# A change to a kernel

A Trainium2 kernel in raw Bass. Each change is traced through the code before it is run; then its result is given, and at the end why.

## The inputs

From the reference program:

~~~python
kernel_name = 'mk_vit_tower_d2_tok_img768_r4_58d432'
~~~

The reference program's inputs, by name, type and shape:

~~~text
x: float32 [64, 3, 224, 224]
L0_tok_W: float32 [192, 768]
L0_tok_b: float32 [192]
L0_attn_ln_w: float32 [192]
L0_attn_w_comp: float32 [192, 128]
L0_attn_w_qkv: float32 [128, 576]
L0_attn_w_reso: float32 [128, 48]
L0_attn_qn_w: float32 [16]
L0_attn_kn_w: float32 [16]
L0_attn_w_outgate: float32 [128, 192]
L0_attn_head_decay: float32 [12]
L0_attn_temperature: float32 [1]
L0_attn_w_proj: float32 [192, 192]
L0_attn_memn_w: float32 [192]
L0_attn_ffn_ln_w: float32 [192]
L0_attn_w1: float32 [192, 512]
L0_attn_w2: float32 [192, 512]
L0_attn_w3: float32 [512, 192]
L0_ffn_ln1_g: float32 [192]
L0_ffn_ln1_b: float32 [192]
L0_ffn_W1: float32 [768, 192]
L0_ffn_b1: float32 [768]
L0_ffn_ln2_g: float32 [768]
L0_ffn_ln2_b: float32 [768]
L0_ffn_W2: float32 [192, 768]
L0_ffn_b2: float32 [192]
L0_ffn_sparsity: float32 []
L1_attn_Wq: float32 [192, 192]
L1_attn_bq: float32 [192]
L1_attn_Wk: float32 [192, 192]
L1_attn_bk: float32 [192]
L1_attn_Wv: float32 [192, 192]
L1_attn_bv: float32 [192]
L1_attn_Wout: float32 [192, 192]
L1_attn_bout: float32 [192]
L1_ffn_w1: float32 [768, 192]
L1_ffn_b1: float32 [768]
L1_ffn_alpha_w1: float32 [768]
L1_ffn_alpha_a1: float32 [192]
L1_ffn_w2: float32 [192, 768]
L1_ffn_b2: float32 [192]
L1_ffn_alpha_w2: float32 [192]
L1_ffn_alpha_a2: float32 [768]
~~~

## The kernel

This version passes the check below. Parts that the changes do not touch are left out, as marked.

~~~python
from contextlib import ExitStack
import numpy as np
import concourse.bass as bass
from concourse import mybir
F32 = mybir.dt.float32
BF16 = mybir.dt.bfloat16
I32 = mybir.dt.int32
ALU = mybir.AluOpType
ACT = mybir.ActivationFunctionType
X = mybir.AxisListType.X
IMAGES, CHANNELS, SIDE, GRID = 64, 3, 224, 14
PATCH = SIDE // GRID
TOKENS = GRID * GRID
D = 192
KT = 2
KP = D // KT
PIX = CHANNELS * PATCH * PATCH
PIX_T = PIX // 128
H, DH = 12, 16
CH = TOKENS // 2
# ... lines 21 to 23 left out
HID = 768
HJ = HID // 128
HG = H // 4
EPS_LN, EPS_RMS = 1e-5, 1e-6
ROUND = 1.5 * 2.0 ** 23
QN, QP = -8.0, 7.0
N_W = D * HID
TILES = IMAGES * TOKENS // 128
COUPLES = TILES // 2
FC = 128
FLAT = 2 * FC
FLATS = IMAGES * TOKENS // FLAT
ROW = 4 * DH + 2 * H + 1
SEARCHED = 32
def reuse(eng, done, n, bufs=2):
    if isinstance(n, int) and n <= bufs:
        return
    eng.wait_ge(done, n - bufs)
def landed(n, buf, dmas=1):
    return (n + (1 - buf)) * (8 * dmas)
class Steps:
    def __init__(self, sem):
        self.sem, self.count = sem, 0
    def begin(self, eng):
        eng.sem_clear(self.sem)
        self.count = 0
    def mark(self, ins):
        self.count += 1
        ins.then_inc(self.sem, 1)
    def wait(self, eng):
        eng.wait_ge(self.sem, self.count)
    def link(self, eng, ins):
        self.mark(ins)
        self.wait(eng)
def pipeline(eng, items, stages, body):
    first = stages + 1
    end = items - (items - first) % 2
    def peeled(step):
        body(*[(step - k + 1, (step - k) % 2) if 0 <= step - k < items else None for k in range(stages)])
    for step in range(first):
        peeled(step)
    with eng.Fori(first, end - 1, 2) as it:
        for u in range(2):
            body(*[(eng.snap(it + (u - k + 1)), (first + u - k) % 2) for k in range(stages)])
    for step in range(end, items + stages - 1):
        peeled(step)
# ... lines 70 to 87 left out
def of_parity(items, p):
    return (items + 1 - p) // 2
# ... lines 90 to 92 left out
        image, at = first // TOKENS, first % TOKENS
# ... lines 94 to 98 left out
        image, at, n = runs[i]
        runs[i:i + 1] = [(image, at, n // 2), (image, at + n // 2, n - n // 2)]
    return runs
def build(nc, t, out, phases=4):
# ... lines 103 to 105 left out
    def psum(name):
        return ctx.enter_context(nc.psum_tensor(name, [128, 512], F32))
    with ctx:
        bank = [psum(f"bank{i}") for i in range(8)]
        scratch = [nc.dram_tensor(f"residual_{i}", (IMAGES, TOKENS, D), F32, kind="Internal").ap()
                   for i in range(3)]
        dst = scratch[:phases - 1] + [out]
        stored = [[sem(f"residual_{p}_stored_{i}") for i in range(2)] for p in "ABCD"]
        quant = Quantile(nc, ctx, sem)
# ... lines 115 to 124 left out
class Quantile:
    def __init__(self, nc, ctx, sem):
        def sb(name, shape, dt=F32):
            return ctx.enter_context(nc.sbuf_tensor(name, shape, dt))
        self.absw = sb("abs_w", [128, 2, N_W // 128])
        self.below = sb("below", [128, 2, N_W // 128], BF16)
        self.found = sb("found_bits", [128, 2], I32)
# ... lines 132 to 135 left out
        self.rank = sb("rank", [128, 4])
        self.ones = sb("ones", [128, 128])
        self.counted = sem("quantile_counted")
        self.summed = sem("quantile_summed")
        self.kept = sem("quantile_bit_kept")
def phase_a(nc, t, dst, bank, sem, stored, quant):
    with ExitStack() as ctx:
        def sb(name, shape, dt=F32):
            return ctx.enter_context(nc.sbuf_tensor("a_" + name, shape, dt))
        def s(name):
            return sem("a_" + name)
        C, N2 = 2, FLAT
        ident = sb("ident", [128, 128])
# ... lines 149 to 157 left out
        row = sb("row", [CH, C, ROW])
# ... lines 159 to 175 left out
        power = sb("power", [128, 2 * H])
        eps = sb("eps", [128, 4, 2 * H])
        pixels = sb("pixels", [128, 2, PIX_T, N2])
        h = sb("h", [FC, 2, C, D])
        stats = sb("stats", [FC, C, 6])
        mv = sb("mv", [FC, 2, C, 2])
# ... lines 182 to 226 left out
        h_new = sb("h_new", [FC, 2, C, D])
        def two_chunks(b):
            return b[:, 0:2 * D].rearrange("p (c d) -> p c d", c=C)
        tok_p, wp_p, down_p = two_chunks(bank[0]), two_chunks(bank[0]), two_chunks(bank[6])
# ... lines 231 to 238 left out
        constants = s("constants_loaded")
        prepped = s("constants_prepared")
# ... lines 241 to 243 left out
        mv_ready = s("ln_stats")
# ... lines 245 to 291 left out
        down_done = s("down_done")
        hn_ready = s("h_new_ready")
# ... lines 294 to 298 left out
        prep_p = s("prepare_on_gpsimd")
        prep_v = s("prepare_on_vector")
# ... lines 301 to 310 left out
        loads = [
            (ident[:], t["ident"]), (w_tok[:], t["w_tok"]), (b_tok[:], t["tok_b"].partition_broadcast(FC)),
            (w_comp[:], t["w_comp"]), (w_lat[:], t["w_lat"]), (w_proj[:], t["w_proj"]),
            (w_gu[:], t["w_gu"]), (w_down[:], t["w_down"]),
            (col[:, 0, :], t["ln_w"].rearrange("(k p) -> p k", p=KP)),
            (col[:, 1, :], t["memn_w"].rearrange("(k p) -> p k", p=KP)),
# ... lines 317 to 333 left out
            def body(s0, s1, s2, s3, s4):
                if s0:
                    n, p = s0
                    reuse(sp, tok_done, n)
                    to = 0
                    for image, at, count in image_runs((n - 1) * FLAT, FLAT, 3):
                        sp.dma_start(pixels[:, p, :, to:to + count], t["pixels"][image][:, :, at:at + count])\
                            .then_inc(pixels_in[p], 16)
                        to += count
                if s1:
                    n, p = s1
                    if n == 1:
                        sp.wait_ge(row_ready, 1)
                        sp.wait_ge(prep_p, 13)
                        for r in range(2):
                            sp.dma_start(row_table[r].rearrange("(c p) x -> p c x", c=C), row[:]).then_inc(row_stored, 16)
                        sp.wait_ge(row_stored, 32)
                    reuse(sp, o_ready, n)
                    reuse(sp, vf_ready, n)
                    for c in range(C):
                        at = ((n - 1) * FLAT + c * FC) % TOKENS
                        sp.dma_start(rows_in[:, p, c, :], window[at:at + FC]).then_inc(rows_loaded[p], 16)
                        sp.dma_start(at_query[:, p, c, :], line[:, at:at + FC]).then_inc(rows_loaded[p], 16)
                if s4:
                    n, p = s4
                    sp.wait_ge(hn_ready, n)
                    sp.dma_start(flat_out[n - 1], h_new[:, p]).then_inc(stored[p], 16)
# ... lines 361 to 730 left out
        def _(dve):
            ts, tt, stt = nc.vector.tensor_scalar, nc.vector.tensor_tensor, nc.vector.scalar_tensor_tensor
            done = [0]
            def prep(ins):
                done[0] += 1
                ins.then_inc(prep_v, 1)
                dve.wait_ge(prep_v, done[0])
# ... lines 738 to 778 left out
            rank = quant.rank
# ... lines 780 to 803 left out
            def body(s0, s1, s2, s3, early):
# ... lines 805 to 850 left out
                if s1:
# ... lines 852 to 863 left out
                    r, half = qk_r[:, 0, :], qk_r[:, 1, :]
# ... lines 865 to 875 left out
                if s1:
                    steps_v.wait(dve)
                    for step in range(3):
# ... lines 879 to 884 left out
                        steps_v.wait(dve)
# ... lines 886 to 902 left out
                if s2:
# ... lines 904 to 906 left out
                    of = [slice(c * H, c * H + H) for c in range(C)]
# ... lines 908 to 917 left out
                if s1:
                    n, p = s1
                    for c in range(C):
                        dve.wait_ge(qks_ready, (n - 1) * 2 + c + 1)
                        dve.wait_ge(qkc_ready, (n - 1) * 2 + c + 1)
                        stt(qk_x[:, c], qk_c[:, c], 1.0, qk_s[:, c], ALU.add, ALU.add).then_inc(rope_ready, 1)
                if s3:
                    gated_ffn(s3[0], 2)
                if s1:
                    n, p = s1
                    for c in range(C):
                        dve.wait_ge(exp_ready, (n - 1) * 2 + c + 1)
                        stt(qk_f[:, p, c, :, 0:DH], qk_e[:, c], 1.0, qk_x[:, c], ALU.min, ALU.max).then_inc(qkf_ready, 1)
                if s3:
                    gated_ffn(s3[0], 3)
                if s2:
# ... lines 934 to 937 left out
                    for c in range(C):
                        last = stt(attn[:, c, :], wp_p[:, c, :], o_r[:, c:c + 1], out_gate[:, p, c, :],
# ... lines 940 to 944 left out
                if s3 and early:
                    dve.wait_ge(quant.summed, s3[0])
                    link(ts(quant.keep[:], sum_p, quant.rank[:, 1:2], None, ALU.is_le))
                    link(tt(quant.keep[:], quant.keep[:], quant.bit[:], ALU.mult))
                    tt(quant.found[:], quant.found[:], quant.keep[:], ALU.bitwise_or).then_inc(quant.kept, 1)
                    link(ts(quant.bit[:], quant.bit[:], 1, None, ALU.logical_shift_right))
                if s3:
                    n, p = s3
                    dve.wait_ge(down_done, n)
                    dve.wait_ge(hx_ready, n)
                    if not (isinstance(n, int) and n <= 2):
                        dve.wait_ge(stored[p], landed(n - 2, p))
                    tt(h_new[:, p], down_p, h_x1[:, p], ALU.add).then_inc(hn_ready, 1)
            pipeline_in_two(dve, FLATS, 4, SEARCHED + 3, body)
def phase_b(nc, t, src, dst, bank, sem, arrived, stored, quant):
    with ExitStack() as ctx:
        def sb(name, shape, dt=F32):
# ... lines 962 to 1045 stand in the diff
        @block.sync
        def _(sp):
            with nc.allow_non_contiguous_dma(reason="small vectors by row"):
                for to, of in loads:
# ... lines 1050 to 1165 stand in the diff
                    link(tt(R[1], R[1], var, ALU.mult))
# ... lines 1167 to 1273 stand in the diff
            return ctx.enter_context(nc.sbuf_tensor("c_" + name, shape, dt))
        def s(name):
            return sem("c_" + name)
        S = IMAGES
        B = 2
        PAIRS = H // 2
        N2 = 256
        ident = sb("ident", [128, 128])
        w_q = sb("w_q", [KP, KT, HG, 128])
        w_k = sb("w_k", [KP, KT, HG, 128])
        w_v = sb("w_v", [KP, KT, 2, D // 2])
        w_out = sb("w_out", [KP, KT, D])
        b_qk = sb("b_qk", [128, 2, HG])
        b_v = sb("b_v", [128, B, D // 2])
        b_out = sb("b_out", [128, D])
        power = sb("power", [128, 2])
        eps = sb("eps", [128, 2])
        h_in = sb("h_in", [128, 2, D])
        h_res = sb("h_res", [128, 2, D])
        stats = sb("stats", [128, 6])
        mv = sb("mv", [128, 2, 2])
        r = sb("r", [128, 2])
        y = sb("y", [128, D])
        y_t = sb("y_t", [KP, 2, KT, 128])
# ... lines 1298 to 1310 left out
        w1 = sb("w1", [KP, KT, HID])
        w2 = sb("w2", [128, HJ, D])
# ... lines 1313 to 1321 left out
        b2 = sb("b2", [128, D])
# ... lines 1323 to 1335 left out
        h_new = sb("h_new", [128, 2, 2, D])
        at_p = bank[3][:KP, 256:256 + KT * 128].rearrange("p (k n) -> p k n", k=KT)
        yt_p = bank[0][:KP, 0:KT * 128].rearrange("p (k n) -> p k n", k=KT)
        xt_p = bank[0][:, :].bitcast(BF16)[:KP, 0:KT * N2].rearrange("p (k n) -> p k n", k=KT)
        q_p, k_p = bank[1][:, 0:HG * 128], bank[2][:, 0:HG * 128]
        up_p = [bank[6], bank[1], bank[2]]
        pt_p = [bank[4][:, 0:3 * 128], bank[5][:, 0:3 * 128]]
        down_p = bank[7][:, 0:2 * D].rearrange("p (c d) -> p c d", c=2)
# ... lines 1344 to 1346 left out
        constants = s("constants_loaded")
        f_constants = s("ffn_constants_loaded")
        prepped = s("prepared")
        v_preset = s("v_preset")
        h_loaded = [s(f"h_loaded_{i}") for i in range(2)]
        res_loaded = [s(f"h_loaded_again_{i}") for i in range(2)]
        front_v = Steps(s("ln_steps_on_vector"))
        mv_ready = s("ln_stats")
        steps_p = Steps(s("ln_steps_on_gpsimd"))
        r_ready = s("ln_scale")
        y_ready = s("y_ready")
        yt_done = s("y_transposed")
        yt_copied = s("y_t_ready")
# ... lines 1360 to 1377 left out
        hb_ready = s("h_plus_bias")
        mid_ready = s("h_between_ready")
        prep_v = Steps(s("ffn_prepare_on_vector"))
        prep_p = Steps(s("ffn_prepare_on_gpsimd"))
# ... lines 1382 to 1392 left out
        up_done = s("up_done")
        gelu_ready = s("gelu_ready")
# ... lines 1395 to 1397 left out
        down_done = s("down_done")
        o_ready = s("down_scaled")
        hn_ready = s("h_new_ready")
        loads = [
            (ident[:], t["ident"]), (w_q[:], t["w_q"]), (w_k[:], t["w_k"]), (w_v[:], t["w_v"]),
            (w_out[:], t["w_out"]), (b_qk[:, 0, :], t["b_q"]), (b_qk[:, 1, :], t["b_k"]),
            (b_out[:], t["b_out"].partition_broadcast(128)),
        ] + [(b_v[64 * o_:64 * o_ + 64, b, :], t["b_v"][o_].partition_broadcast(64)) for o_ in range(2) for b in range(B)]
        f_loads = [
            (w1[:], t["l1_w1"]), (w2[:], t["l1_w2"]),
            (alpha_w1[:], t["alpha_w1"].partition_broadcast(KP)),
            (alpha_w2[:], t["alpha_w2"].partition_broadcast(128)),
            (alpha_a1[:], t["alpha_a1"].partition_broadcast(128)),
            (alpha_a2[:], t["alpha_a2"].partition_broadcast(128)),
            (cols[:, 0, :], t["alpha_w1"].rearrange("(j p) -> p j", p=128)),
            (cols[:, 1, :], t["l1_b1"].rearrange("(j p) -> p j", p=128)),
            (b2[:], t["l1_b2"].partition_broadcast(128)),
        ]
        block = ctx.enter_context(nc.Block())
        def rows_of(dram, n, b):
            return dram.rearrange("i (t b) d -> t b i d", b=B)[n - 1, b]
        def tiles(couples, i):
            def tile(at):
                c = couples[-(at // 2)]
                return (2 * c[0] - 1 + at % 2, at % 2) if c else None
            return [tile(i - k) for k in range(5)]
        @block.sync
        def _(sp):
            with nc.allow_non_contiguous_dma(reason="small vectors by row"):
# ... lines 1427 to 1433 stand in the diff
                    if s0:
                        n, p = s0
                        reuse(sp, y_ready, n)
                        for b in range(B):
                            sp.dma_start(h_in[64 * b:64 * b + 64, p], rows_of(src, n, b)).then_inc(h_loaded[p], 16)
                        if isinstance(n, int) and n == 2:
                            with nc.allow_non_contiguous_dma(reason="small vectors by row"):
                                for to, of in f_loads:
                                    sp.dma_start(to, of).then_inc(f_constants, 16)
                    if s3:
                        n, p = s3
                        reuse(sp, hb_ready, n)
                        for b in range(B):
                            sp.dma_start(h_res[64 * b:64 * b + 64, p], rows_of(src, n, b)).then_inc(res_loaded[p], 16)
                if d[5]:
                    n, p = d[5]
                    sp.wait_ge(hn_ready, n)
                    for c in range(2):
                        for b in range(B):
                            sp.dma_start(rows_of(dst, 2 * n - 1 + c, b), h_new[64 * b:64 * b + 64, p, c])\
                                .then_inc(stored[p], 16)
            pipeline(sp, COUPLES, 6, body)
            for p in range(2):
                sp.wait_ge(stored[p], 64 * of_parity(COUPLES, p))
        @block.tensor
        def _(pe):
            pe.wait_ge(constants, 16 * len(loads))
            pe.wait_ge(prepped, 1)
            pe.wait_ge(v_preset, 2)
            def project_v(n, p, o):
                for b in range(B):
                    for k in range(KT):
                        last = pe.matmul(v_p[64 * o:64 * o + 64, b * 96:(b + 1) * 96],
                                         y_t[:, p, k, 64 * b:64 * b + 64], w_v[:, k, o, :],
# ... lines 1468 to 1475 left out
            def up(two):
                for j in (2 * two, 2 * two + 1):
                    for k in range(KT):
                        last = pe.matmul(up_p[two][:, j % 2 * N2:(j % 2 + 1) * N2], q1[:, k, j * 128:(j + 1) * 128],
                                         xq_t[:, k, :], start=(k == 0), stop=(k == KT - 1))
                last.then_inc(up_done, 1)
            def body(*d):
                for i in range(2):
                    s0, s1, s2, s3, s4 = tiles(d, i)
                    if s2:
# ... lines 1486 to 1489 left out
                        for j in range(4):
                            rws = slice(32 * j, 32 * j + 32)
                            if i == 0 and j == 2 and d[4]:
                                pe.wait_ge(gelu_ready, (d[4][0] - 1) * HJ + 2)
# ... lines 1494 to 1532 left out
                    if s3:
# ... lines 1534 to 1537 left out
                        for half in range(2):
                            for j in range(3):
                                pair = half * 3 + j
# ... lines 1541 to 1603 left out
        def _(act):
            def body(*d):
                for i in range(2):
                    s0, s1, s2, s3, s4 = tiles(d, i)
# ... lines 1608 to 1611 left out
                    if s1:
# ... lines 1613 to 1616 left out
                        for g_ in range(HG):
                            last = nc.scalar.activation(q_t[:, p, g_, :], q_p[:, g_ * 128:(g_ + 1) * 128], ACT.Identity,
                                                        bias=b_qk[:, 0, g_:g_ + 1], scale=DH ** -0.5)
# ... lines 1620 to 1639 left out
                    if i == 1 and d[3]:
# ... lines 1641 to 1648 left out
                        for j in range(HJ):
                            if j % 2 == 0:
                                act.wait_ge(up_done, (n - 1) * 3 + j // 2 + 1)
                            nc.scalar.activation(g[:, p, j, :], up_p[j // 2][:, j % 2 * N2:(j % 2 + 1) * N2], ACT.Gelu,
                                                 bias=cols[:, 1, j:j + 1], scale=cols[:, 0, j:j + 1]).then_inc(gelu_ready, 1)
# ... lines 1654 to 1728 left out
                def prep(ins):
                    prep_v.link(dve, ins)
# ... lines 1731 to 1874 left out
    at = "L0_attn_"
# ... lines 1876 to 1913 left out
~~~

## The check

Each version is built for the chip and then run in the instruction-level simulator with its race detector on. The run must end, and the outputs must be finite and agree with the reference within bounds. A version can fail by a data race, a semaphore race, a deadlock, NaN or inf, wrong values, a read of memory that it has not written, or a refusal by the build. The simulator fills memory that was never written with NaN and refuses most reads of bytes that still belong to an earlier tile. The race detector takes semaphore waits and drains, with what follows from them, as order. Queue order serves between TensorE's matmuls and transposes, except in the row-tile case below; on another engine it does not order a compute instruction's write after an earlier compute instruction's read, whatever the distance. It also counts as data races, when nothing orders them, two engines on one PSUM bank and 32-partition quadrant, reads included; two matmuls from different row tiles of one tiling mode into one bank and quadrant; and two Pool instructions in which different Q7 cores both read or both write the same 16 partitions, the cores being counted from each operand's start partition. A wait on an engine's compute instruction covers its earlier compute instructions. Most reads of SBUF or PSUM bytes last written under another tensor's name are refused, padding included.

## Change 1, to the kernel above

~~~diff
--- before.py
+++ after.py
@@ -962,84 +962,96 @@
             return ctx.enter_context(nc.sbuf_tensor("b_" + name, shape, dt))
         def s(name):
             return sem("b_" + name)
-        HALF = HID // 2
+        N2 = 256
         ident = sb("ident", [128, 128])
         w1 = sb("w1", [KP, KT, HID])
         w2 = sb("w2", [128, HJ, D])
+        w2_c = sb("w2_centred", [128, HJ, D + 1])
         w1_low = sb("w1_low", [KP, KT, HID])
         w2_low = sb("w2_low", [128, HJ, D])
         gb1 = sb("gb1", [KP, 2, KT])
         gb2 = sb("gb2", [128, 2, HJ])
-        b1 = sb("b1", [128, HID])
+        b1 = sb("b1", [128, HJ])
         b2 = sb("b2", [128, D])
-        beta1 = sb("beta1", [KP, KT, 128])
         beta2 = sb("beta2", [128, HJ, 128])
-        power = sb("power", [128, 1])
-        eps = sb("eps", [128, 1])
+        power = sb("power", [128, 2])
+        eps = sb("eps", [128, 2])
         masked = sb("masked", [128, 2, N_W // 128])
         per = sb("per_partition", [128, 4])
         least = sb("least", [128, 4])
         th = sb("thresholds", [128, 8])
         scale = sb("scale", [128, 2])
-        h_in = sb("h_in", [128, 2, D])
-        stats = sb("stats", [128, 6])
-        mv = sb("mv", [128, 2, 2])
-        r = sb("r", [128, 2, 4])
+        h_in = sb("h_in", [128, 2, 2, D])
+        h_res = sb("h_res", [128, 2, 2, D])
+        stats = sb("stats", [128, 2, 2, 6])
+        mv = sb("mv", [128, 2, 2, 2])
+        r = sb("r", [128, 2, 4, 2])
         y = sb("y", [128, 2, D])
-        y_t = sb("y_t", [KP, 2, KT, 128])
+        y_t = sb("y_t", [KP, 2, KT, N2])
+        gelu = sb("gelu", [128, 2, HJ, N2])
+        squares = sb("squares", [128, HJ, N2])
+        square_sum = sb("square_sum", [128, N2])
+        mean2 = sb("mean2", [128, 2, 2])
+        var2 = sb("var2", [128, 2])
+        r2 = sb("r2", [128, 2])
         h_b2 = sb("h_b2", [128, 2, D])
-        z = sb("z", [128, HID])
-        gelu = sb("gelu", [128, 2, HID])
-        stats2 = sb("stats2", [128, 2, 6])
-        mv2 = sb("mv2", [128, 2, 2])
-        r2 = sb("r2", [128, 2, 1])
-        gn = sb("gn", [128, 2, HID])
-        g_t = sb("g_t", [128, HJ, 128])
-        h_new = sb("h_new", [128, 2, D])
-        yt_p = bank[0][:KP, 0:KT * 128].rearrange("p (k n) -> p k n", k=KT)
-        up_p = [bank[1][:, 0:HALF], bank[2][:, 0:HALF]]
-        gt_p = [bank[3][:, 0:3 * 128], bank[4][:, 0:3 * 128]]
-        down_p = bank[5][:, 0:D]
+        h_new = sb("h_new", [128, 2, 2, D])
+        yt_p = bank[0][:KP, 0:KT * N2].rearrange("p (k n) -> p k n", k=KT)
+        up_p = [bank[1 + i][:, :].rearrange("p (j n) -> p j n", j=2) for i in range(3)]
+        down_p = [bank[4 + p][:, 0:2 * (D + 1)].rearrange("p (c d) -> p c d", c=2) for p in range(2)]
+        sq_p = [bank[6 + p][:, 0:2] for p in range(2)]
+        counts_p, cols_p, row_p, mean_p = bank[0][:, 0:4], bank[5][:, 0:HJ], bank[6][:, 0:D], bank[7][:, 0:D]
         constants = s("constants_loaded")
+        late_constants = s("late_constants_loaded")
         prep_v = Steps(s("prepare_on_vector"))
+        prep_p = Steps(s("prepare_on_gpsimd"))
         counts_done = s("counts_ready")
         least_done = s("least_per_partition")
         least_all = s("least_of_all")
         summed = s("counts_summed")
-        rows_ready = s("weights_scaled")
-        beta_done = s("bias_rows_projected")
-        prepped = s("prepared")
+        thresholds = s("thresholds_ready")
+        w1_ternary = s("w1_ternary")
+        w2_ternary = s("w2_ternary")
+        rows_of_beta = s("beta2_by_columns")
+        cols_done = s("bias_columns_projected")
+        row_done = s("bias_row_projected")
+        b1_ready = s("b1_ready")
+        w1_ready = s("w1_ready")
+        w2_scaled = s("w2_scaled")
+        means_done = s("w2_column_means")
+        w2_ready = s("w2_and_b2_ready")
         h_loaded = [s(f"h_loaded_{i}") for i in range(2)]
+        res_loaded = [s(f"h_loaded_again_{i}") for i in range(2)]
         front_v = Steps(s("ln1_steps_on_vector"))
-        middle_v = Steps(s("ln2_steps_on_vector"))
+        square_v = Steps(s("square_steps_on_vector"))
+        var_v = Steps(s("ln2_steps_on_vector"))
         mv_ready = s("ln1_stats")
         r_ready = s("ln1_scale")
         y_ready = s("y_ready")
         yt_done = s("y_transposed")
         yt_copied = s("y_t_ready")
         up_done = s("up_done")
-        z_ready = s("z_ready")
         gelu_ready = s("gelu_ready")
-        mv2_ready = s("ln2_stats")
+        squared = s("squares_summed_over_blocks")
+        sq_done = s("squares_summed")
+        var2_ready = s("ln2_variance")
         r2_ready = s("ln2_scale")
-        gn_ready = s("gn_ready")
-        gt_done = s("gn_transposed")
-        gta_copied = s("g_t_first_half")
-        gtb_copied = s("g_t_second_half")
         hb_ready = s("h_plus_b2")
         down_done = s("down_done")
         hn_ready = s("h_new_ready")
         steps_p = Steps(s("ln1_steps_on_gpsimd"))
-        steps_p2 = Steps(s("ln2_steps_on_gpsimd"))
-        src_t = src.rearrange("i n d -> (i n) d").rearrange("(t p) d -> t p d", p=128)
-        dst_t = dst.rearrange("i n d -> (i n) d").rearrange("(t p) d -> t p d", p=128)
+        src_t = src.rearrange("i n d -> (i n) d").rearrange("(t c p) d -> t p c d", p=128, c=2)
+        dst_t = dst.rearrange("i n d -> (i n) d").rearrange("(t c p) d -> t p c d", p=128, c=2)
         loads = [
-            (ident[:], t["ident"]), (w1[:], t["f_w1"]), (w2[:], t["f_w2"]),
+            (w1[:], t["f_w1"]), (ident[:], t["ident"]),
             (gb1[:, 0, :], t["ln1_g"].rearrange("(k p) -> p k", p=KP)),
             (gb1[:, 1, :], t["ln1_b"].rearrange("(k p) -> p k", p=KP)),
+            (b1[:], t["ffn_b1"].rearrange("(j p) -> p j", p=128)),
+        ]
+        late_loads = [
+            (w2[:], t["f_w2"]),
             (gb2[:, 0, :], t["ln2_g"].rearrange("(k p) -> p k", p=128)),
             (gb2[:, 1, :], t["ln2_b"].rearrange("(k p) -> p k", p=128)),
-            (b1[:], t["ffn_b1"].partition_broadcast(128)),
             (b2[:], t["ffn_b2"].partition_broadcast(128)),
         ]
         block = ctx.enter_context(nc.Block())
@@ -1050,116 +1062,157 @@
                     sp.dma_start(to, of).then_inc(constants, 16)
             for p in range(2):
                 sp.wait_ge(arrived[p], 16 * of_parity(FLATS, p))
-            def body(s0, s1, s2, s3, s4):
+            def body(s0, s1, s2, s3, s4, s5):
                 if s0:
                     n, p = s0
                     reuse(sp, y_ready, n)
+                    sp.dma_start(h_in[:, p], src_t[n - 1]).then_inc(h_loaded[p], 16)
+                    if isinstance(n, int) and n == 1:
+                        with nc.allow_non_contiguous_dma(reason="small vectors by row"):
+                            for to, of in late_loads:
+                                sp.dma_start(to, of).then_inc(late_constants, 16)
+                if s3:
+                    n, p = s3
                     reuse(sp, hb_ready, n)
-                    sp.dma_start(h_in[:, p], src_t[n - 1]).then_inc(h_loaded[p], 16)
-                if s4:
-                    n, p = s4
+                    sp.dma_start(h_res[:, p], src_t[n - 1]).then_inc(res_loaded[p], 16)
+                if s5:
+                    n, p = s5
                     sp.wait_ge(hn_ready, n)
                     sp.dma_start(dst_t[n - 1], h_new[:, p]).then_inc(stored[p], 16)
-            pipeline(sp, TILES, 5, body)
+            pipeline(sp, COUPLES, 6, body)
             for p in range(2):
-                sp.wait_ge(stored[p], 8 * TILES)
+                sp.wait_ge(stored[p], 16 * of_parity(COUPLES, p))
         @block.tensor
         def _(pe):
             pe.wait_ge(counts_done, 1)
-            pe.matmul(bank[0][:, 0:4], quant.ones[:], per[:], start=True, stop=True).then_inc(summed, 1)
-            pe.wait_ge(rows_ready, 1)
-            for half in range(2):
-                for k in range(KT):
-                    pe.matmul(up_p[half], beta1[:, k, :], w1[:, k, half * HALF:(half + 1) * HALF],
-                              start=(k == 0), stop=(k == KT - 1))
-            for j in range(HJ):
-                last = pe.matmul(down_p, beta2[:, j, :], w2[:, j, :], start=(j == 0), stop=(j == HJ - 1))
-            last.then_inc(beta_done, 1)
-            pe.wait_ge(prepped, 1)
-            def up(n, p, half):
-                if not (isinstance(n, int) and n == 1):
-                    pe.wait_ge(z_ready, (n - 1) * 2)
-                for k in range(KT):
-                    last = pe.matmul(up_p[half], y_t[:, p, k, :], w1[:, k, half * HALF:(half + 1) * HALF],
-                                     start=(k == 0), stop=(k == KT - 1))
-                last.then_inc(up_done, 1)
-            def body(s0, s1, s2, s3):
-                if s2:
-                    pe.wait_ge(yt_copied, s2[0])
-                    up(*s2, 0)
+            pe.matmul(counts_p, quant.ones[:], per[:], start=True, stop=True).then_inc(summed, 1)
+            def bias_columns():
+                pe.wait_ge(w1_ternary, 1)
+                for j in range(HJ):
+                    for k in range(KT):
+                        last = pe.matmul(cols_p[:, j:j + 1], w1[:, k, j * 128:(j + 1) * 128], gb1[:, 1, k:k + 1],
+                                         start=(k == 0), stop=(k == KT - 1))
+                last.then_inc(cols_done, 1)
+            def second_weights():
+                pe.wait_ge(w2_ternary, 1)
+                pe.wait_ge(rows_of_beta, 1)
+                for j in range(HJ):
+                    last = pe.matmul(row_p, beta2[:, j, :], w2[:, j, :], start=(j == 0), stop=(j == HJ - 1))
+                last.then_inc(row_done, 1)
+                pe.wait_ge(w2_scaled, 1)
+                for j in range(HJ):
+                    last = pe.matmul(mean_p, quant.ones[:], w2_c[:, j, 0:D], start=(j == 0), stop=(j == HJ - 1))
+                last.then_inc(means_done, 1)
+            def body(s0, s1, s2, s3, s4, s5):
+                if s2:
+                    n, p = s2
+                    pe.wait_ge(yt_copied, n)
+                    if isinstance(n, int) and n == 1:
+                        bias_columns()
+                        pe.wait_ge(w1_ready, 1)
+                    for pair in range(3):
+                        if not (isinstance(n, int) and n == 1):
+                            pe.wait_ge(gelu_ready, (n - 2) * HJ + 2 * pair + 2)
+                        for j in (2 * pair, 2 * pair + 1):
+                            for k in range(KT):
+                                last = pe.matmul(up_p[pair][:, j % 2, :], w1[:, k, j * 128:(j + 1) * 128],
+                                                 y_t[:, p, k, :], start=(k == 0), stop=(k == KT - 1))
+                        last.then_inc(up_done, 1)
+                if s1:
+                    n, p = s1
+                    pe.wait_ge(y_ready, n)
+                    if isinstance(n, int) and n == 1:
+                        pe.wait_ge(constants, 16 * len(loads))
+                    reuse(pe, yt_copied, n, 1)
+                    for c in range(2):
+                        for k in range(KT):
+                            last = pe.transpose(yt_p[:, k, c * 128:(c + 1) * 128], y[:, c, k * KP:(k + 1) * KP], ident[:])
+                    last.then_inc(yt_done, 1)
+                if s2 and isinstance(s2[0], int) and s2[0] == 1:
+                    second_weights()
                 if s3:
                     n, p = s3
-                    pe.wait_ge(gn_ready, n)
-                    for half in range(2):
-                        for j in range(3):
-                            at = (half * 3 + j) * 128
-                            last = pe.transpose(gt_p[half][:, j * 128:(j + 1) * 128], gn[:, p, at:at + 128], ident[:])
-                        last.then_inc(gt_done, 1)
-                if s2:
-                    up(*s2, 1)
-                if s1:
-                    n, p = s1
-                    pe.wait_ge(y_ready, n)
-                    reuse(pe, yt_copied, n, 1)
-                    for k in range(KT):
-                        last = pe.transpose(yt_p[:, k, :], y[:, p, k * KP:(k + 1) * KP], ident[:])
-                    last.then_inc(yt_done, 1)
-                if s3:
-                    n, p = s3
-                    pe.wait_ge(gta_copied, n)
-                    pe.wait_ge(gtb_copied, n)
-                    reuse(pe, hn_ready, n, 1)
-                    for j in range(HJ):
-                        last = pe.matmul(down_p, g_t[:, j, :], w2[:, j, :], start=(j == 0), stop=(j == HJ - 1))
+                    pe.wait_ge(gelu_ready, n * HJ)
+                    reuse(pe, hn_ready, n)
+                    if isinstance(n, int) and n == 1:
+                        pe.wait_ge(w2_ready, 1)
+                    for c in range(2):
+                        for j in range(HJ):
+                            last = pe.matmul(down_p[p][:, c, :], gelu[:, p, j, c * 128:(c + 1) * 128], w2_c[:, j, :],
+                                             start=(j == 0), stop=(j == HJ - 1))
                     last.then_inc(down_done, 1)
-            pipeline(pe, TILES, 4, body)
+                    pe.wait_ge(squared, n)
+                    for c in range(2):
+                        last = pe.matmul(sq_p[p][:, c:c + 1], square_sum[:, c * 128:(c + 1) * 128], quant.ones[:, 0:1],
+                                         start=True, stop=True)
+                    last.then_inc(sq_done, 1)
+            pipeline(pe, COUPLES, 6, body)
         @block.scalar
         def _(act):
-            def gelus(n, p, half):
-                act.wait_ge(z_ready, (n - 1) * 2 + half + 1)
-                hs = slice(half * HALF, (half + 1) * HALF)
-                nc.scalar.activation(gelu[:, p, hs], z[:, hs], ACT.Gelu_apprx_tanh).then_inc(gelu_ready, 1)
-            def body(s0, s1, s2, s3):
+            def second_weights():
+                act.wait_ge(late_constants, 16 * len(late_loads))
+                for j in range(HJ):
+                    last = nc.scalar.activation(beta2[:, j, :], quant.ones[:], ACT.Identity, scale=gb2[:, 1, j:j + 1])
+                last.then_inc(rows_of_beta, 1)
+                act.wait_ge(w2_ternary, 1)
+                act.wait_ge(thresholds, 2)
+                for j in range(HJ):
+                    last = nc.scalar.activation(w2_c[:, j, 0:D], w2[:, j, :], ACT.Identity, scale=gb2[:, 0, j:j + 1])
+                last.then_inc(w2_scaled, 1)
+            def body(s0, s1, s2, s3, s4, s5):
                 if s2:
                     n, p = s2
-                    reuse(act, gn_ready, n)
-                    gelus(n, p, 0)
-                if s3:
-                    n, p = s3
-                    act.wait_ge(gt_done, (n - 1) * 2 + 1)
-                    reuse(act, down_done, n, 1)
-                    nc.scalar.copy(g_t[:, 0:3, :].rearrange("p j n -> p (j n)"), gt_p[0]).then_inc(gta_copied, 1)
-                if s2:
-                    gelus(*s2, 1)
+                    reuse(act, down_done, n)
+                    reuse(act, squared, n)
+                    if isinstance(n, int) and n == 1:
+                        act.wait_ge(b1_ready, 1)
+                    for j in range(HJ):
+                        if j % 2 == 0:
+                            act.wait_ge(up_done, (n - 1) * 3 + j // 2 + 1)
+                        nc.scalar.activation(gelu[:, p, j, :], up_p[j // 2][:, j % 2, :], ACT.Gelu_apprx_tanh,
+                                             bias=b1[:, j:j + 1]).then_inc(gelu_ready, 1)
                 if s1:
                     n, p = s1
                     act.wait_ge(yt_done, n)
                     if not (isinstance(n, int) and n <= 2):
-                        act.wait_ge(up_done, (n - 2) * 2)
+                        act.wait_ge(up_done, (n - 2) * 3)
                     nc.scalar.copy(y_t[:, p], yt_p).then_inc(yt_copied, 1)
-            pipeline(act, TILES, 4, body)
+                    if isinstance(n, int) and n == 1:
+                        second_weights()
+            pipeline(act, COUPLES, 6, body)
         @block.gpsimd
         def _(pool):
-            tt = nc.gpsimd.tensor_tensor
+            tt, ts = nc.gpsimd.tensor_tensor, nc.gpsimd.tensor_scalar
             nc.gpsimd.memset(power[:], -0.5)
             nc.gpsimd.memset(eps[:], EPS_LN)
             pool.wait_ge(least_done, 1)
             nc.gpsimd.partition_all_reduce(least[:, 2:4], least[:, 0:2], 128, bass.bass_isa.ReduceOp.max)\
                 .then_inc(least_all, 1)
-            pool.wait_ge(prepped, 1)
-            def body(s0, s1, s2, s3):
-                if s2:
-                    n, p = s2
-                    steps_p2.begin(pool)
-                    pool.wait_ge(mv2_ready, n)
-                    steps_p2.link(pool, tt(r2[:, p], mv2[:, p, 1:2], eps[:], ALU.add))
-                    tt(r2[:, p], r2[:, p], power[:], ALU.pow).then_inc(r2_ready, 1)
+            def second_weights():
+                prep_p.begin(pool)
+                pool.wait_ge(late_constants, 16 * len(late_loads))
+                pool.wait_ge(thresholds, 1)
+                prep_p.mark(nc.gpsimd.memset(w2_c[:, :, D:D + 1], 1.0))
+                prep_p.mark(ts(w2_low[:], w2[:], th[:, 5:6], None, ALU.is_lt))
+                prep_p.wait(pool)
+                prep_p.link(pool, ts(w2[:], w2[:], th[:, 3:4], None, ALU.is_gt))
+                tt(w2[:], w2[:], w2_low[:], ALU.subtract).then_inc(w2_ternary, 1)
+            def body(s0, s1, s2, s3, s4, s5):
+                if s4:
+                    n, p = s4
+                    pool.wait_ge(var2_ready, n)
+                    reuse(pool, hn_ready, n, 1)
+                    tt(r2[:], var2[:], power[:], ALU.pow).then_inc(r2_ready, 1)
+                    pool.wait_ge(res_loaded[p], landed(n, p))
+                    if isinstance(n, int) and n == 1:
+                        pool.wait_ge(w2_ready, 1)
+                    tt(h_b2[:], h_res[:, p], b2[:].unsqueeze(1).broadcast_to([128, 2, D]), ALU.add).then_inc(hb_ready, 1)
                 if s0:
                     n, p = s0
                     steps_p.begin(pool)
                     pool.wait_ge(mv_ready, n)
                     link = lambda ins: steps_p.link(pool, ins)
-                    var, R = mv[:, p, 1:2], [r[:, p, i:i + 1] for i in range(4)]
+                    var, R = mv[:, p, :, 1], [r[:, p, i, :] for i in range(4)]
                     link(tt(R[0], var, eps[:], ALU.add))
                     link(tt(R[0], R[0], power[:], ALU.pow))
                     link(tt(R[1], R[0], R[0], ALU.mult))
@@ -1167,107 +1220,119 @@
                     link(tt(R[1], R[1], eps[:], ALU.add))
                     link(tt(R[2], R[1], power[:], ALU.pow))
                     tt(R[3], R[2], R[0], ALU.mult).then_inc(r_ready, 1)
-                if s1:
-                    n, p = s1
-                    reuse(pool, hn_ready, n)
-                    pool.wait_ge(h_loaded[p], landed(n, p))
-                    tt(h_b2[:, p], h_in[:, p], b2[:], ALU.add).then_inc(hb_ready, 1)
-            pipeline(pool, TILES, 4, body)
+                    if isinstance(n, int) and n == 1:
+                        second_weights()
+            pipeline(pool, COUPLES, 6, body)
         @block.vector
         def _(dve):
             ts, tt, stt = nc.vector.tensor_scalar, nc.vector.tensor_tensor, nc.vector.scalar_tensor_tensor
-            prep_v.begin(dve)
             def prep(ins):
                 prep_v.link(dve, ins)
-            found = quant.found[:].bitcast(F32)
-            rank = quant.rank
-            for m in range(2):
-                prep(ts(quant.below[:, m, :], quant.absw[:, m, :], found[:, m:m + 1], None, ALU.is_le, ALU.add,
-                        accum_out=per[:, m:m + 1]))
-                prep(nc.vector.tensor_reduce(per[:, 2 + m:3 + m], quant.absw[:, m, :], X, ALU.add))
-                prep(ts(masked[:, m, :], quant.absw[:, m, :], found[:, m:m + 1], 3e38, ALU.is_le, ALU.mult))
-                prep(tt(masked[:, m, :], masked[:, m, :], quant.absw[:, m, :], ALU.max))
-            nc.vector.tensor_reduce(least[:, 0:2], masked[:], X, ALU.min, negate=True).then_inc(least_done, 1)
-            nc.vector.tensor_copy(th[:, 7:8], rank[:, 1:2]).then_inc(counts_done, 1)
-            dve.wait_ge(counts_done, 1)
-            dve.wait_ge(summed, 1)
-            dve.wait_ge(least_all, 1)
-            prep(ts(th[:, 7:8], th[:, 7:8], 1.0, None, ALU.add))
-            prep(ts(th[:, 0:2], bank[0][:, 0:2], th[:, 7:8], None, ALU.is_le))
-            prep(ts(scale[:], bank[0][:, 2:4], 1.0 / N_W, None, ALU.mult))
-            prep(ts(least[:, 2:4], least[:, 2:4], -1.0, None, ALU.mult))
-            prep(tt(th[:, 2:4], th[:, 0:2], least[:, 2:4], ALU.mult))
-            prep(ts(th[:, 0:2], th[:, 0:2], -1.0, 1.0, ALU.mult, ALU.add))
-            prep(tt(th[:, 0:2], th[:, 0:2], found, ALU.mult))
-            prep(tt(th[:, 2:4], th[:, 2:4], th[:, 0:2], ALU.add))
-            prep(ts(th[:, 6:7], rank[:, 2:3], -1.0, 1.0, ALU.mult, ALU.add))
-            prep(ts(th[:, 2:4], th[:, 2:4], rank[:, 2:3], None, ALU.mult))
-            prep(stt(th[:, 2:4], found, th[:, 6:7], th[:, 2:4], ALU.mult, ALU.add))
-            prep(ts(th[:, 4:6], th[:, 2:4], -1.0, None, ALU.mult))
-            dve.wait_ge(constants, 16 * len(loads))
-            for w, low, m, P in ((w1, w1_low, 0, KP), (w2, w2_low, 1, 128)):
-                prep(ts(low[:], w[:], th[:P, 4 + m:5 + m], None, ALU.is_lt))
-                prep(stt(w[:].rearrange("p a b -> p (a b)"), w[:].rearrange("p a b -> p (a b)"), th[:P, 2 + m:3 + m],
-                         low[:].rearrange("p a b -> p (a b)"), ALU.is_gt, ALU.subtract))
-                prep(ts(w[:], w[:], scale[:P, m:m + 1], None, ALU.mult))
-            for k in range(KT):
-                prep(ts(beta1[:, k, :], quant.ones[:KP, :], gb1[:, 1, k:k + 1], None, ALU.mult))
-            for j in range(HJ):
-                prep(ts(beta2[:, j, :], quant.ones[:], gb2[:, 1, j:j + 1], None, ALU.mult))
-            nc.vector.tensor_copy(th[:, 0:1], th[:, 7:8]).then_inc(rows_ready, 1)
-            dve.wait_ge(beta_done, 1)
-            for half in range(2):
-                hs = slice(half * HALF, (half + 1) * HALF)
-                prep(tt(b1[:, hs], up_p[half], b1[:, hs], ALU.add))
-            prep(tt(b2[:], down_p, b2[:], ALU.add))
-            for k in range(KT):
-                prep(ts(w1[:, k, :], w1[:, k, :], gb1[:, 0, k:k + 1], None, ALU.mult))
-            for j in range(HJ):
-                prep(ts(w2[:, j, :], w2[:, j, :], gb2[:, 0, j:j + 1], None, ALU.mult))
-            nc.vector.tensor_copy(th[:, 1:2], th[:, 7:8]).then_inc(prepped, 1)
-            def bias(n, half):
-                hs = slice(half * HALF, (half + 1) * HALF)
-                dve.wait_ge(up_done, (n - 1) * 2 + half + 1)
-                tt(z[:, hs], up_p[half], b1[:, hs], ALU.add).then_inc(z_ready, 1)
-            def body(s0, s1, s2, s3):
-                if s2:
-                    bias(s2[0], 0)
+            def ln1_stats(n, p):
+                front_v.begin(dve)
+                dve.wait_ge(h_loaded[p], landed(n, p))
+                for c in range(2):
+                    last = nc.vector.bn_stats(stats[:, p, c, :], h_in[:, p, c, :])
+                front_v.link(dve, last)
+                for c in range(2):
+                    last = nc.vector.bn_aggr(mv[:, p, c, :], stats[:, p, c, :])
+                last.then_inc(mv_ready, 1)
+            def normalise(n, p):
+                dve.wait_ge(r_ready, n)
+                reuse(dve, yt_done, n, 1)
+                for c in range(2):
+                    last = ts(y[:, c, :], h_in[:, p, c, :], mv[:, p, c, 0:1], r[:, p, 3, c:c + 1], ALU.subtract, ALU.mult)
+                last.then_inc(y_ready, 1)
+            def count_weights():
+                prep_v.begin(dve)
+                found = quant.found[:].bitcast(F32)
+                for m in range(2):
+                    prep(ts(quant.below[:, m, :], quant.absw[:, m, :], found[:, m:m + 1], None, ALU.is_le, ALU.add,
+                            accum_out=per[:, m:m + 1]))
+                    prep(nc.vector.tensor_reduce(per[:, 2 + m:3 + m], quant.absw[:, m, :], X, ALU.add))
+                    prep(ts(masked[:, m, :], quant.absw[:, m, :], found[:, m:m + 1], 3e38, ALU.is_le, ALU.mult))
+                    prep(tt(masked[:, m, :], masked[:, m, :], quant.absw[:, m, :], ALU.max))
+                nc.vector.tensor_reduce(least[:, 0:2], masked[:], X, ALU.min, negate=True).then_inc(least_done, 1)
+                nc.vector.tensor_copy(th[:, 7:8], quant.rank[:, 1:2]).then_inc(counts_done, 1)
+            def make_thresholds():
+                found, rank = quant.found[:].bitcast(F32), quant.rank
+                dve.wait_ge(counts_done, 1)
+                dve.wait_ge(summed, 1)
+                dve.wait_ge(least_all, 1)
+                prep(ts(th[:, 7:8], th[:, 7:8], 1.0, None, ALU.add))
+                prep(ts(th[:, 0:2], counts_p[:, 0:2], th[:, 7:8], None, ALU.is_le))
+                prep(ts(scale[:], counts_p[:, 2:4], 1.0 / N_W, None, ALU.mult))
+                prep(ts(least[:, 2:4], least[:, 2:4], -1.0, None, ALU.mult))
+                prep(tt(th[:, 2:4], th[:, 0:2], least[:, 2:4], ALU.mult))
+                prep(ts(th[:, 0:2], th[:, 0:2], -1.0, 1.0, ALU.mult, ALU.add))
+                prep(tt(th[:, 0:2], th[:, 0:2], found, ALU.mult))
+                prep(tt(th[:, 2:4], th[:, 2:4], th[:, 0:2], ALU.add))
+                prep(ts(th[:, 6:7], rank[:, 2:3], -1.0, 1.0, ALU.mult, ALU.add))
+                prep(ts(th[:, 2:4], th[:, 2:4], rank[:, 2:3], None, ALU.mult))
+                prep(stt(th[:, 2:4], found, th[:, 6:7], th[:, 2:4], ALU.mult, ALU.add))
+                ts(th[:, 4:6], th[:, 2:4], -1.0, None, ALU.mult).then_inc(thresholds, 1)
+            def first_weights():
+                dve.wait_ge(constants, 16 * len(loads))
+                dve.wait_ge(thresholds, 1)
+                prep(ts(w1_low[:], w1[:], th[:KP, 4:5], None, ALU.is_lt))
+                stt(w1[:].rearrange("p a b -> p (a b)"), w1[:].rearrange("p a b -> p (a b)"), th[:KP, 2:3],
+                    w1_low[:].rearrange("p a b -> p (a b)"), ALU.is_gt, ALU.subtract).then_inc(w1_ternary, 1)
+                prep(ts(gb1[:, 0, :], gb1[:, 0, :], scale[:KP, 0:1], None, ALU.mult))
+                dve.wait_ge(late_constants, 16 * len(late_loads))
+                ts(gb2[:, 0, :], gb2[:, 0, :], scale[:, 1:2], None, ALU.mult).then_inc(thresholds, 1)
+                dve.wait_ge(cols_done, 1)
+                for k in range(KT):
+                    last = ts(w1[:, k, :], w1[:, k, :], gb1[:, 0, k:k + 1], None, ALU.mult)
+                last.then_inc(w1_ready, 1)
+                stt(b1[:], cols_p, scale[:, 0:1], b1[:], ALU.mult, ALU.add).then_inc(b1_ready, 1)
+            def second_weights():
+                dve.wait_ge(row_done, 1)
+                dve.wait_ge(means_done, 1)
+                stt(b2[:], row_p, scale[:, 1:2], b2[:], ALU.mult, ALU.add)
+                stt(w2_c[:, :, 0:D], mean_p.unsqueeze(1).broadcast_to([128, HJ, D]), -1.0 / HID, w2_c[:, :, 0:D],
+                    ALU.mult, ALU.add).then_inc(w2_ready, 1)
+            def body(s0, s1, s2, s3, s4, s5):
+                if s4:
+                    n, p = s4
+                    var_v.begin(dve)
+                    dve.wait_ge(down_done, n)
+                    dve.wait_ge(sq_done, n)
+                    var_v.link(dve, ts(mean2[:, 0, :], down_p[p][:, :, D], 1.0 / HID, None, ALU.mult))
+                    var_v.link(dve, tt(mean2[:, 1, :], mean2[:, 0, :], mean2[:, 0, :], ALU.mult))
+                    var_v.link(dve, stt(var2[:], sq_p[p], 1.0 / HID, mean2[:, 1, :], ALU.mult, ALU.subtract))
+                    ts(var2[:], var2[:], 0.0, EPS_LN, ALU.max, ALU.add).then_inc(var2_ready, 1)
                 if s3:
                     n, p = s3
-                    dve.wait_ge(gt_done, n * 2)
-                    nc.vector.tensor_copy(g_t[:, 3:6, :].rearrange("p j n -> p (j n)"), gt_p[1]).then_inc(gtb_copied, 1)
-                if s1:
-                    n, p = s1
-                    dve.wait_ge(r_ready, n)
-                    ts(y[:, p], h_in[:, p], mv[:, p, 0:1], r[:, p, 3:4], ALU.subtract, ALU.mult).then_inc(y_ready, 1)
-                if s2:
-                    n, p = s2
-                    bias(n, 1)
-                    middle_v.begin(dve)
-                    for half in range(2):
-                        hs = slice(half * HALF, (half + 1) * HALF)
-                        dve.wait_ge(gelu_ready, (n - 1) * 2 + half + 1)
-                        last = nc.vector.bn_stats(stats2[:, half, :], gelu[:, p, hs])
-                    middle_v.link(dve, last)
-                    nc.vector.bn_aggr(mv2[:, p, :], stats2[:].rearrange("p a b -> p (a b)")).then_inc(mv2_ready, 1)
-                if s0:
-                    n, p = s0
-                    front_v.begin(dve)
-                    dve.wait_ge(h_loaded[p], landed(n, p))
-                    front_v.link(dve, nc.vector.bn_stats(stats[:], h_in[:, p]))
-                    nc.vector.bn_aggr(mv[:, p, :], stats[:]).then_inc(mv_ready, 1)
-                if s3:
-                    n, p = s3
-                    dve.wait_ge(down_done, n)
+                    square_v.begin(dve)
+                    dve.wait_ge(gelu_ready, n * HJ)
+                    reuse(dve, squared, n, 1)
+                    square_v.link(dve, tt(squares[:], gelu[:, p], gelu[:, p], ALU.mult))
+                    reuse(dve, sq_done, n, 1)
+                    nc.vector.tensor_reduce(square_sum[:], squares[:].rearrange("p j n -> p n j"), X, ALU.add)\
+                        .then_inc(squared, 1)
+                if s1 and not (isinstance(s1[0], int) and s1[0] == 1):
+                    normalise(*s1)
+                if s2 and isinstance(s2[0], int) and s2[0] == 1:
+                    first_weights_done()
+                if s4:
+                    n, p = s4
+                    dve.wait_ge(r2_ready, n)
                     dve.wait_ge(hb_ready, n)
                     if not (isinstance(n, int) and n <= 2):
                         dve.wait_ge(stored[p], landed(n - 2, p))
-                    tt(h_new[:, p], down_p, h_b2[:, p], ALU.add).then_inc(hn_ready, 1)
-                if s2:
-                    n, p = s2
-                    dve.wait_ge(r2_ready, n)
-                    ts(gn[:, p], gelu[:, p], mv2[:, p, 0:1], r2[:, p], ALU.subtract, ALU.mult).then_inc(gn_ready, 1)
-            pipeline(dve, TILES, 4, body)
+                    for c in range(2):
+                        last = stt(h_new[:, p, c, :], down_p[p][:, c, 0:D], r2[:, c:c + 1], h_b2[:, c, :], ALU.mult, ALU.add)
+                    last.then_inc(hn_ready, 1)
+                if s0 and not (isinstance(s0[0], int) and s0[0] == 1):
+                    ln1_stats(*s0)
+            def first_weights_done():
+                second_weights()
+            count_weights()
+            ln1_stats(1, 0)
+            make_thresholds()
+            normalise(1, 0)
+            first_weights()
+            pipeline(dve, COUPLES, 6, body)
 def phase_c(nc, t, src, dst, bank, sem, arrived, stored):
     with ExitStack() as ctx:
         def sb(name, shape, dt=F32):
@@ -1427,7 +1492,7 @@
                 for to, of in loads:
                     sp.dma_start(to, of).then_inc(constants, 16)
             for p in range(2):
-                sp.wait_ge(arrived[p], 8 * TILES)
+                sp.wait_ge(arrived[p], 16 * of_parity(COUPLES, p))
             def body(*d):
                 for i in range(2):
                     s0, s1, s2, s3, s4 = tiles(d, i)
~~~

### Trace

1. Hunks in order.
 - Phase B tensors: tiles become couples of 256 tokens. New are `w2_c`, `h_res`, `squares`, `square_sum`, `mean2`, `var2`; `b1` is now by column. Banks: 0 transposes and counts, 1-3 up, 4-5 down, 6-7 squares, with `cols_p` in 5, `row_p` in 6, `mean_p` in 7.
 - Semaphores: `prepped`, `z_ready` and `gn_ready` go, among others; `thresholds`, `w1_ready`, `w2_ready`, `squared`, `sq_done`, `var2_ready` and others come.
 - SP: late loads, a second residual load, storing in the sixth stage.
 - PE, ACT, Pool, DVE: weight preparation moves into the first steps; the second LayerNorm is applied after the down projection.
 - Phase C: waits `16 * of_parity(COUPLES, p)`.

2. Trip counts. COUPLES = 49. `pipeline(eng, 49, 6)` has first = 7 and end = 49; steps 0-6 are peeled, the loop runs 7-48, and 49-53 are peeled. Every n==1 branch falls in a peeled step. Parity 0 gets 25 stores (400) and parity 1 gets 24 (384), which equals both the final SP wait and phase C's wait. `landed(1,0)`=16, `landed(2,1)`=16, `landed(3,0)`=32: one DMA each.

3. Can start-up deadlock? DVE counts weights, takes statistics of item 1 and waits `summed` and `least_all`; PE and Pool need only `counts_done` and `least_done`. Pool then gives `r_ready` 1, DVE normalises and issues `w1_ternary`. PE step 1 transposes; ACT copies and enters `second_weights`, needing `thresholds` 2, which DVE increments before `cols_done`. PE step 2 gets `yt_copied` 1 and `w1_ternary`, gives `cols_done`, and receives `w1_ready`. DVE step 2 normalises item 2 before waiting `row_done`, so PE's `y_ready` 2 arrives before PE's own second weights. PE step 3 waits `w2_ready`, given in DVE step 2. No cycle.

4. Steady state, item n. PE down runs at step n+2 and waits `gelu_ready` 6n (ACT step n+1) and `hn_ready` n-2 (DVE step n+1). DVE step n+2 gives `squared` n after needing `gelu_ready` 6n and `sq_done` n-1. DVE step n+3 needs `down_done` n, `sq_done` n, then `r2_ready` and `hb_ready` from Pool step n+3, which needs SP's residual load from step n+2. At the last item n = 49 these are steps 51 and 52, and the store is at 53. It drains.

5. PSUM. Up bank: PE waits `(n - 2) * HJ + 2 * pair + 2`; n=2, pair 0 gives 2, exactly the first pair read by ACT. Bank 0: `yt_copied` n-1, and for the counts `y_ready` 1 follows DVE's reads. Banks 4-7: `hn_ready` n-2 covers the reads of both down and squares. `cols_p` in bank 5 and `row_p`/`mean_p` in 6/7 are read before `w2_ready`, which PE awaits before item 1's down matmuls. Widths 512, 386, 192 and 2 fit a bank. The Trainium skill's PSUM page says a first matmul clears written-bits over a bank but not data; each group here closes before the next opens, so finished columns stay.

6. Reused SBUF, with write-after-read needing a wait.
 - `y`: `yt_done` n-1.
 - `stats[p]`: item n+2 follows `r_ready` n.
 - `mv[p]`: item n+2 follows normalise(n+1), which waited `yt_done` n, hence `y_ready` n; Pool's `r[p]` inherits this through `mv_ready`.
 - `y_t[p]`: `up_done` 3(n-2).
 - `gelu[p]`: `down_done` and `squared` n-2.
 - `squares`: `squared` n-1; `square_sum`: `sq_done` n-1.
 - `var2`: DVE awaited `r2_ready` n-1 in the previous step.
 - `r2`, `h_b2`: `hn_ready` n-1 precedes both writes.
 - `h_in`, `h_res`, `h_new`: `y_ready`, `hb_ready`, `stored`.

7. Preparation data. `w2_c` column D is Pool's memset, waited before `w2_ternary`; columns 0:D are ACT's, ordered through `w2_scaled` and `means_done` to DVE's centring. `w1` is scaled in place after `cols_done`. `b2` is covered by `w2_ready` on the later instruction. `gb2[:, 0]` reaches ACT by `thresholds` 2; its half 1 is other bytes.

8. Values. Sum of (g - mean)·G·W equals sum of g·(GW - column mean), so centring with -1/HID is exact algebra. The ones column gives the sum of g, and the squares give the variance; clamp, then eps, then power -0.5. Biases use unscaled ternary weights times `scale`. Threshold columns 2/4 serve w1 and 3/5 serve w2, as before.

9. Operands. No new Pool instruction touches PSUM. Each DVE instruction takes at most one PSUM tensor. All bytes of `h_res` and `late_loads` are loaded before use. New large tiles (`gelu` 12288 B, `squares` 6144 B) leave phase B far under the limit.

10. The removed Pool wait on `prepped` also ordered the memsets of `power` and `eps`. Does anything replace it? Item 1's `tt(R[0], var, eps[:], ALU.add)` follows `mv_ready` 1, which DVE issues before waiting `least_all`; that wait proves nothing about Pool. Between the memset and the read stand the wait on `least_done` and `partition_all_reduce`. It is a read after a write on one queue, on the same partitions and so the same Q7 core. The Trainium skill's GPSIMD page puts the stale-read danger on partitions that a different core wrote, and says a core starts an instruction after finishing its share of the previous one. The stated check denies queue order to a write after a read, which this is not. `power` is read after the first link, which covers the memset.

11. Forecast: waits, counts, banks and algebra close. The riskiest new access is Pool's first read of `eps`, resting on the per-core order with a whole instruction between; a stricter detector would call it a data race. A pass is more likely.

Verdict before the run: it passes the check (chance of passing: 66 in 100).

### Result

The version failed with a data race.

~~~text
RaceCondition: Single-core race (core 0)
READ(b_eps) without proper synchronization with prior op WRITE(b_eps) which is Pool instruction #2274, but this READ is only synchronized with Pool instructions through #2272.
Prior Instruction I-5820 :  PL Memset out=[dt.float32@b_eps_set:[[2, 128], [1, 2]]] mode=Const constant=925353388 
Current Instruction I-5825 :  PL TensorTensor wait:S[b_ln1_stats]>=1 out=[dt.float32@b_r_set:[[16, 128], [1, 2]]] in=[dt.float32@b_mv_set+1:[[8, 128], [2, 2]], dt.float32@b_eps_set:[[2, 128], [1, 2]]] op=AluOpType.add  update:S[b_ln1_steps_on_gpsimd]++1
~~~

## Trying a fix

The message puts the write of `b_eps` at Pool instruction #2274, `nc.gpsimd.memset(eps[:], EPS_LN)`, and the read at item 1's `tt(R[0], var, eps[:], ALU.add)`, ordered behind Pool only through #2272. The read waits for `b_ln1_stats` >= 1. DVE gives that count inside `ln1_stats(1, 0)`, before `make_thresholds` waits for `least_all`, so it carries nothing from this phase's Pool. Pool's own wait on `least_done` is also a DVE count. The change removed `pool.wait_ge(prepped, 1)`, which came after DVE's wait on `least_all`, so it ordered both memsets. Step 10 took queue order as enough; the check does not. A repair can supply a completed Pool count, or an explicit drain on Pool, between memset and read. Marking the `eps` memset and waiting there covers the earlier `power` memset too, and keeps the early start.

~~~diff
--- before.py
+++ after.py
@@ -1185,10 +1185,10 @@
             tt, ts = nc.gpsimd.tensor_tensor, nc.gpsimd.tensor_scalar
             nc.gpsimd.memset(power[:], -0.5)
-            nc.gpsimd.memset(eps[:], EPS_LN)
+            prep_p.begin(pool)
+            prep_p.link(pool, nc.gpsimd.memset(eps[:], EPS_LN))
             pool.wait_ge(least_done, 1)
             nc.gpsimd.partition_all_reduce(least[:, 2:4], least[:, 0:2], 128, bass.bass_isa.ReduceOp.max)\
                 .then_inc(least_all, 1)
             def second_weights():
-                prep_p.begin(pool)
                 pool.wait_ge(late_constants, 16 * len(late_loads))
                 pool.wait_ge(thresholds, 1)
~~~

Pool now waits for `prep_p` 1 before any later instruction, so both memsets precede every read of `eps` and `power`. The wait needs no other engine and cannot deadlock. `second_weights` runs once and carries the count on: its two marks wait for 3 and its link for 4, with no second clear. No space or semaphore is added. The remaining risk is a later fault that the early stop hid in the new steady state or in the values. Chance of passing: 82 in 100.

The patched version passed the check.

The run confirms that one counted wait after the `eps` memset ends the race, and the check found no second fault; the patched version was not run on a chip. The check also takes a drain as order, so a completed Pool count is not the only repair that it would accept. The patch cures the fault: the early statistics stay, and Pool only waits for its own memsets before `least_done`. Running the count on in `second_weights` was not tested apart. The printed lines show no other place to mend.

## Why change 1 failed

The deciding rule is the check's: semaphore waits and drains, with what follows from them, are order, and queue order serves between TensorE's matmuls and transposes, except in the row-tile case. A wait on a compute instruction covers its engine's earlier compute instructions, which is how `prepped`, through `least_all`, protected the memsets.

Harm on a chip is unclear: the GPSIMD page reports stale reads across different cores; here the same cores write and read, with `partition_all_reduce` between.

The trace in hindsight. Step 10 went wrong. It found the exact pair, the removed `prepped` wait and that the wait on `mv_ready` 1 "proves nothing about Pool", then closed the matter with "The stated check denies queue order to a write after a read, which this is not."

That read one sentence as the whole rule. The wait on `least_done` and the intervening `partition_all_reduce` supply no order for the memset. The printed phase B code itself links the dependent Pool steps that compute `r` with `steps_p.link(pool, ins)`, which showed the need.

Step 11 inherited the error and left the race to "a stricter detector". Step 10's remark on `power` holds: the wait after the first link covers its memset. The patched version passed, so the count arithmetic of steps 2 and 5 stands.

To carry over. When a change removes an engine's start-up wait, find for each memset on that engine a semaphore wait or a drain that covers it before the first read. Under this check, queue order on Pool does not serve even for a same-core read after a write.
